# A change to a kernel

A Trainium2 kernel in raw Bass. Each change is traced through the code before it is run; then its result is given, and at the end why.

## The inputs

The reference program's inputs, by name, type and shape:

~~~text
x: float32 [4, 256, 256]
ctx_1024: float32 [4, 256, 128]
mask_BxS2_bf1: bool [4, 256]
L0_xattn_Wq: float32 [128, 128]
L0_xattn_bq: float32 [128]
L0_xattn_Wk: float32 [128, 128]
L0_xattn_bk: float32 [128]
L0_ffn_w_norm: float32 [256]
L0_ffn_w_gv: float32 [2048, 256]
L0_ffn_w_out: float32 [256, 1024]
L1_xattn_Wq: float32 [256, 2048]
L1_xattn_Wk: float32 [128, 1024]
L1_xattn_Wv: float32 [128, 1024]
L1_xattn_Wo: float32 [2048, 256]
L1_ffn_gate_w: float32 [256, 768]
L1_ffn_up_w: float32 [256, 768]
L1_ffn_down_w: float32 [768, 256]
L1_ffn_gate_scale: float32 [768]
L1_ffn_up_scale: float32 [768]
L1_ffn_down_scale: float32 [256]
~~~

## The kernel

This version passes the check below. Parts that the changes do not touch are left out, as marked.

~~~python
from contextlib import ExitStack
import concourse.bass as bass
from concourse import mybir
P = 128
F32 = mybir.dt.float32
F32R = mybir.dt.float32r
BF16 = mybir.dt.bfloat16
I32 = mybir.dt.int32
U8 = mybir.dt.uint8
ALU = mybir.AluOpType
ACT = mybir.ActivationFunctionType
AX = mybir.AxisListType
EPS = 1e-5
ROUND = 1.5 * 2.0**23
MASKED = 1e30
FP8_STEP = 1.5 * 2.0**20
FP8_LEAST = 2.0**-6
FP8_OVER = 3.4028e38 / 460.0
def xattn_ffn_kernel(nc, x, ctxT, mask, wq0T, bq, wk0T, bk, w_norm, wgvT, woutT, wq, wk, wv, wo,
                     w8, gate_scale, up_scale, down_scale, out):
    T, D = x.shape
    C = ctxT.shape[0]
    B, S = mask.shape
    NT = T // P
    TB = NT // B
    KD = D // P
    SC = S // P
    HID = woutT.shape[0]
    KH = HID // P
    HEADS = wq.shape[1] // P
    PAIRS = wk.shape[1] // P
    INNER = gate_scale.shape[1] * P
    KI = INNER // P
    TOK = TB * P
    HALF = T // 2
    TH = HALF // P
    RING = 2
    CHUNK = 1024
    EIGHTS = PAIRS // 2
    PIECE = w8.shape[1] // (B * EIGHTS)
    SCALE = float(P) ** -0.5
# ... lines 42 to 47 left out
    with ExitStack() as ctx:
        def sem(name):
            return ctx.enter_context(nc.semaphore(name))
        def tile(stack, name, shape, dt=F32):
            return stack.enter_context(nc.sbuf_tensor(name, shape, dt))
# ... lines 53 to 157 left out
        pb = ctx.enter_context(nc.psum_tensor("pb", [P, 8, 512], F32))
        def bank(n):
            return pb[:, n, :]
        def bank16(n):
            return pb[:, n, :].bitcast(BF16)
# ... lines 163 to 209 left out
        WQ_PARTS = [(k, n) for n in range(HEADS * P // CHUNK) for k in range(KD)]
        SPLITS = [(wk, wk_hi[:], wk_lo[:]), (wv, wv_hi[:], wv_lo[:])]
        SPLITS += [(wq_v[:, k, n * CHUNK:(n + 1) * CHUNK], wq_hi[:, k, n * CHUNK:(n + 1) * CHUNK],
                    wq_lo[:, k, n * CHUNK:(n + 1) * CHUNK]) for k, n in WQ_PARTS]
        EARLY_SPLITS = len(SPLITS)
        HPC = CHUNK // D
        SPLITS += [(wo_v[:, h:h + HPC, :], wo_hi[:, h:h + HPC, :], wo_lo[:, h:h + HPC, :])
                   for h in range(0, HEADS, HPC)]
        NS = len(SPLITS)
        LAST = 2
        ABS_PARTS = 6
        ctx_raw = xb[:].rearrange("p t d -> p (t d)")[:, 0:B * S]
        CTX = B * S // 2
        def ctx_part(n):
            return slice(n * CTX, (n + 1) * CTX)
        def tiles(b):
            return slice(TB * b, TB * (b + 1))
        def kv_slot(i, k_tile, v_tile):
            if i % 2 == 0:
                return k_tile[:, (i // 2 + 1) % RING, :]
            return v_tile[:, ((i + 1) // 2) % RING, :, :].rearrange("p c n -> p (c n)")
        FREE8 = 2
        FREE = 1
        def staged(n):
            return stage[:, n % 2, :]
        def landed(eng, n):
            eng.wait_ge(ld_stage[n % 2], 16 * (n // 2 + 1))
        def as_f32(ap):
            return ap.bitcast(F32)
        block = ctx.enter_context(nc.Block())
        @block.sync
        def _(sp):
# ... lines 242 to 251 left out
            for dst, src in ((gsc4, gate_scale), (usc4, up_scale)):
                sp.dma_start(dst[:], src).then_inc(ld_scales, 16)
            for n in range(NS):
                if n >= 2:
                    sp.wait_ge(split_hi, n - 1)
# ... lines 257 to 260 left out
                sp.dma_start(dst, SPLITS[n][0]).then_inc(ld_stage[n % 2], 16)
            sp.wait_ge(split_hi, NS)
            sp.wait_ge(split_lo, NS - LAST)
            sp.wait_ge(split_lo_v, LAST)
            with sp.Fori(0, B) as b:
                for q in range(EIGHTS):
# ... lines 267 to 273 left out
        def _(pool):
# ... lines 275 to 282 left out
            g.tensor_copy(identb[:], identf[:]).then_inc(ident_done, 1)
            def split(n):
                pool.wait_ge(split_hi, n + 1)
                raw, lo, hi = staged(n), SPLITS[n][2], SPLITS[n][1]
                if n >= EARLY_SPLITS:
                    raw = raw.rearrange("p (h d) -> p h d", d=D)
                g.tensor_tensor(lo, raw, as_f32(hi), ALU.subtract).then_inc(split_lo, 1)
            def power(planes, b, ve_done, rstd_done):
                pool.wait_ge(ve_done, b + 1)
                g.tensor_tensor(rstd[:, planes, tiles(b)], ve[:, planes, tiles(b)], nhalf[:, planes, tiles(b)], ALU.pow).then_inc(rstd_done, 1)
                pool.wait_ge(rstd_done, b + 1)
            def rows(dst, src, b, done):
                for t in range(TB):
                    tt = TB * b + t
                    g.tensor_scalar(dst[:, t, :], src[:, tt, :], nmean[:, tt:tt + 1], rstd[:, 0, tt:tt + 1],
                                    ALU.add, ALU.mult).then_inc(done, 1)
            def rows1(b):
                power(slice(0, 1), b, ve1_done, rstd1_done)
                if b >= 2:
                    pool.wait_ge(xnT_ps, b - 1)
                rows(xn1[:, b % 2, :, :], xa, b, xn_done)
            def probs1(b):
                pool.wait_ge(erec_done, b + 1)
                for t in range(SC):
                    g.tensor_scalar(pr[:, b % 2, t, :], pr[:, b % 2, t, :], erec[:, b, t:t + 1], 1.0,
                                    ALU.mult, ALU.mult).then_inc(norm1_done, 1)
            def base(b):
                power(slice(0, 2), b, ve2_done, rstd2_done)
                rows(xb[:, tiles(b), :], xa, b, h0_done)
                pool.wait_ge(h0_done, TB * (b + 1))
                g.tensor_tensor(xb[:, tiles(b), :], xb[:, tiles(b), :], xa[:, tiles(b), :], ALU.add).then_inc(base_done, 1)
            def quantised(b):
                pool.wait_ge(hr_done, b + 1)
                g.tensor_scalar(hq[:, b, :, :], gbuf[:, b % 2, :, :], -ROUND, 1.0, ALU.add, ALU.mult).then_inc(hq_done, 1)
            def ternary_out(n):
                pool.wait_ge(tern_clip, 4 + n + 1)
                g.tensor_scalar(wout8[:, 4 * n:4 * n + 4, :].rearrange("p k n -> p (k n)"), wraw[:, 4 + n, :], -ROUND, 1.0,
                                ALU.add, ALU.mult).then_inc(wout8_done, 1)
# ... lines 321 to 332 left out
            quantised(1)
            split(0)
            ternary_out(0)
            ternary_out(1)
            def integers(j):
                if j >= 2:
                    pool.wait_ge(uqT_ps, j - 1)
                pool.wait_ge(ur_done, j + 1)
                g.tensor_scalar(uq[:, j % 2, :], ur[:], -ROUND, 1.0, ALU.add, ALU.mult).then_inc(uq_done, 1)
            def rows3(b):
                power(slice(0, 1), b, ve3_done, rstd3_done)
                if b >= 1:
                    pool.wait_ge(xT_ps, b)
                rows(xn3, xb, b, xn3_done)
            for j in range(NT):
# ... lines 348 to 352 left out
                if j in (1, 2):
                    quantised(j + 1)
                if j + 1 < NS - LAST:
                    split(j + 1)
            rows3(B - 2)
            rows3(B - 1)
            def slots(b):
                g.tensor_copy(cs_hi[:], as_f32(ctx_hi[:, bass.ts(b, S)])).then_inc(slot_done, 1)
                g.tensor_copy(cs_lo[:], as_f32(ctx_lo[:, bass.ts(b, S)])).then_inc(slot_done, 1)
            pool.wait_ge(mask_step, 4)
            def normalise(count):
                pool.wait_ge(srec_done, count)
                pool.sem_inc(pool_passed, 1)
                for k in range(2):
                    g.tensor_scalar(sm[:, k, :], sm[:, k, :], srec[:, k:k + 1], mask_now[:, S:S + 1],
                                    ALU.mult, ALU.mult).then_inc(norm_done, 1)
# ... lines 369 to 387 left out
                        pool.wait_ge(over8_done, n + 1)
                        g.tensor_tensor(w8r[:, bass.ds(n * PIECE, PIECE)], sum8, step8, ALU.add).then_inc(w8_done, 1)
            pool.wait_ge(ve3_done, B + 1)
            g.tensor_tensor(rstd[:, 0, :], ve[:, 0, :], nhalf[:, 0, :], ALU.pow).then_inc(rstd3_done, 1)
        @block.scalar
        def _(act):
            a = nc.scalar
            def split(n):
                landed(act, n)
                raw = staged(n)
                if n >= EARLY_SPLITS:
                    raw = raw.rearrange("p (h d) -> p h d", d=D)
                a.activation(SPLITS[n][1], raw, ACT.Copy).then_inc(split_hi, 1)
            for n, w in enumerate((wq0T, wk0T)):
                act.dma_start(w0[:, n, :], w).then_inc(ld_w0, 16)
            for n, v in enumerate((bq, bk)):
                act.dma_start(bqk[:, n:n + 1], v.rearrange("(p a) -> p a", a=1)).then_inc(ld_w0, 16)
            act.wait_ge(ld_w0, 64)
            a.activation(w0_hi[:], w0[:], ACT.Copy).then_inc(w0hi_done, 1)
            for n in range(2):
                act.wait_ge(ld_ctx[n], 16)
                a.activation(ctx_hi[:, ctx_part(n)], ctx_raw[:, ctx_part(n)], ACT.Copy).then_inc(ctx_hi_done, 1)
            def sums(n):
                act.wait_ge(ld_wraw[n], 16)
                if n >= 1:
                    act.wait_ge(wabs_done, n)
                a.activation(ur[:], wraw[:, n, :], ACT.Abs, accum_out=wabs[:, n:n + 1]).then_inc(wabs_done, 1)
            def projected1(b):
                act.wait_ge(qk_ps, b + 1)
                if b >= 2:
                    act.wait_ge(e_ps, b - 1)
                for n in range(2):
                    a.activation(qk_hi[:, b % 2, n * S:(n + 1) * S], bank(4 * (b % 2))[:, n * S:(n + 1) * S], ACT.Identity,
                                 bias=bqk[:, n:n + 1]).then_inc(qk_hi_done, 1)
            def rows1(b):
                act.wait_ge(xnT_ps, b + 1)
                if b >= 2:
                    act.wait_ge(x1_ps, b - 1)
                a.activation(xnT_hi[:, b % 2, :, :].rearrange("p k t -> p (k t)"), bank(4 * (b % 2) + 1), ACT.Copy).then_inc(xnT_hi_done, 1)
            def exps1(b):
                act.wait_ge(emax_done, b + 1)
                if b >= 2:
                    act.wait_ge(aT_ps, b - 1)
                for t in range(SC):
                    a.activation(pr[:, b % 2, t, :], bank(4 * (b % 2) + 2)[:, t * S:(t + 1) * S], ACT.Exp,
                                 bias=emax[:, b, t:t + 1], accum_out=esum[:, b, t:t + 1]).then_inc(exp1_done, 1)
            def probs1(b):
                act.wait_ge(aT_ps, b + 1)
                if b >= 1:
                    act.wait_ge(x1_ps, b)
                a.activation(aT_hi[:].rearrange("p k t -> p (k t)"), bank(4 * (b % 2) + 3), ACT.Copy).then_inc(aT_hi_done, 1)
            projected1(0)
            projected1(1)
            rows1(0)
            exps1(0)
            exps1(1)
            rows1(1)
            probs1(0)
            projected1(2)
            for n in range(3):
                sums(n)
            probs1(1)
            sums(3)
            exps1(2)
            rows1(2)
            projected1(3)
            probs1(2)
            for n in range(4, ABS_PARTS):
                sums(n)
            exps1(3)
            rows1(3)
            def ternary(n):
                act.wait_ge(tern_clip, n + 1)
                a.activation(wgv8[:, n // 2, n % 2 * CHUNK:(n % 2 + 1) * CHUNK], wraw[:, n, :], ACT.Identity,
                             bias=minus_round[:]).then_inc(wgv8_done, 1)
            for n in range(2):
                ternary(n)
            probs1(3)
            for n in range(2, 4):
                ternary(n)
            split(0)
            def keys_or_values(count, i):
                act.wait_ge(kv_ps, count)
                a.activation(kv_slot(i, k_hi, v_hi), bank(7), ACT.Copy).then_inc(kv_hi_done, 1)
            for j in range(NT + 2):
                if j < NT:
                    act.wait_ge(gate_ps, j + 1)
                    if j >= 1:
                        act.wait_ge(u_done, j)
                    a.activation(sg[:], pb[:, 2:4, :].rearrange("p k n -> p (k n)"), ACT.Silu, scale=gsc[:, j:j + 1]).then_inc(silu_done, 1)
                if 1 <= j <= NT:
                    act.wait_ge(uqs_done, j)
                    if j >= 2:
                        act.wait_ge(uq_done, j - 1)
                    a.activation(ur[:], u[(j - 1) % 2], ACT.Identity, bias=plus_round[:], scale=uqs[:, j - 1:j]).then_inc(ur_done, 1)
                if j >= 2:
                    act.wait_ge(uqT_ps, j - 1)
                    if j >= 3:
                        act.wait_ge(ffn_ps, j - 2)
                    a.activation(uqT[:].rearrange("p k t -> p (k t)"), bank16(5), ACT.Copy).then_inc(uqT_done, 1)
                if j != NT:
                    split(min(j + 1, NS - 1))
                if j >= NT:
                    keys_or_values(j - NT + 1, j - NT - 2)
                if j >= 5 and j % TB == 1:
                    b = (j - 5) // TB
                    act.wait_ge(xT_ps, b + 1)
                    a.activation(xT_hi[:, :, b * TOK:(b + 1) * TOK], bank(4).rearrange("p (k t) -> p k t", k=KD), ACT.Copy).then_inc(xT_hi_done, 1)
            act.wait_ge(xT_ps, B)
            a.activation(xT_hi[:, :, (B - 1) * TOK:B * TOK], bank(4).rearrange("p (k t) -> p k t", k=KD), ACT.Copy).then_inc(xT_hi_done, 1)
            def queries(count):
                act.wait_ge(q_ps, count)
                a.activation(q_hi[:], bank(0), ACT.Copy, scale=-SCALE).then_inc(q_hi_done, 1)
            def exps(done):
                for k in range(4):
                    act.wait_ge(sm_done, done + k + 1)
                    a.activation(sm[:, k, :], sm[:, k, :], ACT.Exp, bias=smin[:, k:k + 1], scale=-1.0,
                                 accum_out=ssum[:, k:k + 1]).then_inc(exp_done, 1)
            queries(1)
            exps(0)
            with act.Fori(0, B) as b:
                for i in range(PAIRS):
                    queries(b * PAIRS + i + 2)
                    for c in range(SC):
                        act.wait_ge(pT_ps, b * (SC * PAIRS) + SC * i + c + 1)
                        a.activation(pT_hi[:, c, :], bank(3 + c), ACT.Copy).then_inc(pT_hi_done, 1)
                    keys_or_values(b * PAIRS + i + 3, i)
                    exps(b * (4 * PAIRS) + 4 * (i + 1))
                    act.wait_ge(oT_ps, b * PAIRS + i + 1)
                    a.activation(oT_hi[:, i % 2, :], bank(5), ACT.Copy).then_inc(oT_hi_done, 1)
            act.wait_ge(ld_scales, 48)
            with act.Fori(0, 2) as h:
                for k in range(KD):
                    act.wait_ge(x4T_ps, h * KD + k + 1)
                    a.activation(x4T_hi[:, k, :], bank(k), ACT.Copy).then_inc(x4T_hi_done, 1)
                for i in range(KI + 1):
                    if i < KI:
                        act.wait_ge(g4_ps, h * KI + i + 1)
                        if i >= 1:
                            act.wait_ge(fuse_done, h * KI + i)
                        a.activation(silu4[:], bank(2 + i % 2), ACT.Silu, scale=gsc4[:, i:i + 1]).then_inc(silu4_done, 1)
                    if i >= 1:
                        act.wait_ge(fuse_done, h * KI + i)
                        a.activation(f_hi[:, (i - 1) % 2, :], fuse[:], ACT.Copy).then_inc(f_hi_done, 1)
        @block.vector
        def _(dve):
            v = nc.vector
            for starts_free in (pT_lo_done, oT_lo_done, x3_done, dsc_done, y_done, w8_done):
                dve.sem_inc(starts_free, FREE)
            dve.sem_inc(sum8_done, FREE8)
            v.memset(ve[:], 1.0).then_inc(filled, 1)
            v.memset(onesf[:], 1.0).then_inc(filled, 1)
            v.memset(plus_round[:], ROUND)
            v.memset(minus_round[:], -ROUND).then_inc(filled, 1)
            for t in (ctx_hi[:, B * S:], ctx_lo[:, B * S:]):
                v.memset(as_f32(t), 0.0).then_inc(filled, 1)
            for t in (xT_hi[:, :, B * TOK:], xT_lo[:, :, B * TOK:]):
                v.memset(as_f32(t), 0.0).then_inc(filled, 1)
            dve.wait_ge(w0hi_done, 1)
            v.tensor_tensor(w0_lo[:], w0[:], as_f32(w0_hi[:]), ALU.subtract).then_inc(w0lo_done, 1)
            for n in range(2):
                dve.wait_ge(ctx_hi_done, n + 1)
                v.tensor_tensor(ctx_lo[:, ctx_part(n)], ctx_raw[:, ctx_part(n)], as_f32(ctx_hi[:, ctx_part(n)]), ALU.subtract).then_inc(ctx_lo_done, 1)
            bn_count = [0]
            def stats(src, sl):
                for t in range(sl.start, sl.stop):
                    v.bn_stats(bnst[:, t, :], src[:, t, :]).then_inc(bn_done, 1)
                bn_count[0] += sl.stop - sl.start
                dve.wait_ge(bn_done, bn_count[0])
                for t in range(sl.start, sl.stop):
                    v.bn_aggr(mv[:, t, :], bnst[:, t, :]).then_inc(mv_done, 1)
                dve.wait_ge(mv_done, bn_count[0])
                v.tensor_scalar(nmean[:, sl], mv[:, sl, 0], -1.0, None, ALU.mult)
            def stats1(b):
                dve.wait_ge(ld_x[b], 16)
                stats(xa, tiles(b))
                v.tensor_scalar(ve[:, 0, tiles(b)], mv[:, tiles(b), 1], EPS, None, ALU.add).then_inc(ve1_done, 1)
            def qk_low(b):
                dve.wait_ge(qk_hi_done, 2 * (b + 1))
                for n in range(2):
                    cols = slice(n * S, (n + 1) * S)
                    v.scalar_tensor_tensor(qk_lo[:, b % 2, cols], bank(4 * (b % 2))[:, cols], bqk[:, n:n + 1],
                                           as_f32(qk_hi[:, b % 2, cols]), ALU.add, ALU.subtract).then_inc(qk_lo_done, 1)
            def rows1_low(b):
                dve.wait_ge(xnT_hi_done, b + 1)
                v.tensor_tensor(xnT_lo[:, b % 2, :, :].rearrange("p k t -> p (k t)"), bank(4 * (b % 2) + 1),
                                as_f32(xnT_hi[:, b % 2, :, :]).rearrange("p k t -> p (k t)"), ALU.subtract).then_inc(xnT_lo_done, 1)
            def maxima1(b):
                dve.wait_ge(e_ps, b + 1)
                v.tensor_reduce(emax[:, b, :], bank(4 * (b % 2) + 2).rearrange("p (t s) -> p t s", s=S), AX.X, ALU.max,
                                negate=True).then_inc(emax_done, 1)
            def inverse1(b):
                dve.wait_ge(exp1_done, SC * (b + 1))
                v.reciprocal(erec[:, b, :], esum[:, b, :]).then_inc(erec_done, 1)
            def probs1_low(b):
                dve.wait_ge(aT_hi_done, b + 1)
                if b >= 1:
                    dve.wait_ge(x1_ps, b)
                v.tensor_tensor(aT_lo[:].rearrange("p k t -> p (k t)"), bank(4 * (b % 2) + 3),
                                as_f32(aT_hi[:]).rearrange("p k t -> p (k t)"), ALU.subtract).then_inc(aT_lo_done, 1)
            def added1(b):
                dve.wait_ge(x1_ps, b + 1)
                sl = tiles(b)
                v.tensor_tensor(xa[:, sl, :].rearrange("p t d -> p (t d)"), bank(4 * (b % 2) + 3), xa[:, sl, :].rearrange("p t d -> p (t d)"),
                                ALU.add).then_inc(x1_done, 1)
            def weight_means():
                dve.wait_ge(wsum_ps, 1)
                for n, count in enumerate((D * 2 * HID, HID * D)):
                    v.tensor_scalar(wmean[:, n:n + 1], bank(5)[:, n:n + 1], 1.0 / count, EPS, ALU.mult, ALU.max).then_inc(wmean_done, 1)
                dve.wait_ge(wmean_done, 2)
                v.reciprocal(wscale[:], wmean[:]).then_inc(wmean_done, 1)
                dve.wait_ge(wmean_done, 3)
            def ternary(n):
                w = wraw[:, n, :]
                which = n // 4
                v.tensor_scalar(w, w, wscale[:, which:which + 1], ROUND, ALU.mult, ALU.add).then_inc(tern_sum, 1)
                dve.wait_ge(tern_sum, n + 1)
                v.tensor_scalar(w, w, ROUND + 1.0, ROUND - 1.0, ALU.min, ALU.max).then_inc(tern_clip, 1)
            def centred(b):
                sl = tiles(b)
# ... lines 608 to 621 left out
            def h_next(ins):
                h_count[0] += 1
                ins.then_inc(h_step, 1)
                dve.wait_ge(h_step, h_count[0])
            def scaled(b):
                sl = tiles(b)
                dve.wait_ge(gmax_done, b + 1)
                dve.wait_ge(rstd2_done, b + 1)
                h_next(v.tensor_tensor(hmax[:, sl], hmax[:, sl], rstd[:, 1, sl], ALU.mult))
                h_next(v.tensor_scalar(hstep[:, sl], hmax[:, sl], EPS, 1.0 / 127.0, ALU.max, ALU.mult))
                h_next(v.reciprocal(hrec[:, sl], hstep[:, sl]))
                h_next(v.tensor_tensor(hqs[:, sl], hrec[:, sl], rstd[:, 1, sl], ALU.mult))
                for t in range(TB):
                    tt = TB * b + t
                    ins = v.tensor_scalar(gbuf[:, b % 2, t, :], gbuf[:, b % 2, t, :], hqs[:, tt:tt + 1], ROUND, ALU.mult, ALU.add)
                ins.then_inc(hr_done, 1)
            def transposed(b):
                v.tensor_scalar(gsc[:, tiles(b)], hstep[:, tiles(b)], wmean[:, 0:1], None, ALU.mult)
                dve.wait_ge(hqT_ps, b + 1)
                if b >= 2:
                    dve.wait_ge(value_ps, TB * (b - 1))
                v.tensor_copy(hqT[:, b % 2, :, :].rearrange("p k t -> p (k t)"), bank16(1 if b == 0 else 7)[:, 0:KD * TOK]).then_inc(hqT_done, 1)
            u_count = [0]
            def u_next(ins):
                u_count[0] += 1
                ins.then_inc(u_step, 1)
                dve.wait_ge(u_step, u_count[0])
# ... lines 649 to 655 left out
                one = slice(j, j + 1)
                u_next(v.tensor_reduce(umax[:, one], u[j % 2], AX.X, ALU.max, apply_absolute_value=True))
                u_next(v.tensor_scalar(ucl[:, one], umax[:, one], gsc[:, one], EPS, ALU.mult, ALU.max))
                u_next(v.reciprocal(urec[:, one], ucl[:, one]))
                v.tensor_scalar(uqs[:, one], urec[:, one], gsc[:, one], 127.0, ALU.mult, ALU.mult).then_inc(uqs_done, 1)
                v.tensor_scalar(osc[:, one], ucl[:, one], 1.0 / 127.0, wmean[:, 1:2], ALU.mult, ALU.mult).then_inc(osc_done, 1)
            def second(j):
                dve.wait_ge(ffn_ps, j + 1)
                dve.wait_ge(osc_done, j + 1)
                dve.wait_ge(base_done, j // TB + 1)
                v.scalar_tensor_tensor(xb[:, j, :], bank(6)[:, 0:D], osc[:, j:j + 1], xb[:, j, :], ALU.mult, ALU.add).then_inc(x2_done, 1)
            def third_stats(b):
                dve.wait_ge(x2_done, TB * (b + 1))
                stats(xb, tiles(b))
                v.tensor_scalar(ve[:, 0, tiles(b)], mv[:, tiles(b), 1], EPS, None, ALU.add).then_inc(ve3_done, 1)
            def third_low(b):
                dve.wait_ge(xT_hi_done, b + 1)
                cols = slice(b * TOK, (b + 1) * TOK)
                v.tensor_tensor(xT_lo[:, :, cols], bank(4).rearrange("p (k t) -> p k t", k=KD), as_f32(xT_hi[:, :, cols]),
                                ALU.subtract).then_inc(xT_lo_done, 1)
            def mask_values():
                dve.wait_ge(ld_mask, 16)
                v.tensor_reduce(mask_all[:, 0:B, S], mask_all[:, 0:B, 0:S], AX.X, ALU.max).then_inc(mask_step, 1)
                dve.wait_ge(mask_step, 1)
                v.tensor_scalar(mask_all[:, 0:B, 0:S], mask_all[:, 0:B, 0:S], -MASKED, MASKED, ALU.mult, ALU.add).then_inc(mask_step, 1)
                v.memset(mask_all[:, B, :], 0.0).then_inc(mask_step, 2)
            def split_low(n):
                dve.wait_ge(split_hi, n + 1)
                v.tensor_tensor(SPLITS[n][2], staged(n).rearrange("p (h d) -> p h d", d=D), as_f32(SPLITS[n][1]), ALU.subtract).then_inc(split_lo_v, 1)
            def kv_low(count, i):
                dve.wait_ge(kv_hi_done, count)
                v.tensor_tensor(kv_slot(i, k_lo, v_lo), bank(7), as_f32(kv_slot(i, k_hi, v_hi)), ALU.subtract).then_inc(kv_lo_done, 1)
            def first_slots():
                v.tensor_copy(cs_hi[:], as_f32(ctx_hi[:, 0:S])).then_inc(slot_done, 1)
                v.tensor_copy(cs_lo[:], as_f32(ctx_lo[:, 0:S])).then_inc(slot_done, 1)
                dve.wait_ge(mask_step, 4)
                v.tensor_copy(mask_now[:], mask_all[:, 0, :]).then_inc(maskslot_done, 1)
            stats1(0)
            stats1(1)
            qk_low(0)
            qk_low(1)
            maxima1(0)
            maxima1(1)
            rows1_low(0)
            inverse1(0)
            rows1_low(1)
            inverse1(1)
            stats1(2)
            probs1_low(0)
            qk_low(2)
            added1(0)
            probs1_low(1)
            stats1(3)
            maxima1(2)
            added1(1)
            inverse1(2)
            rows1_low(2)
            qk_low(3)
            probs1_low(2)
            centred(0)
            maxima1(3)
            dve.wait_ge(wabs_done, ABS_PARTS)
            v.tensor_reduce(wpart[:, 0:1], wabs[:, 0:4], AX.X, ALU.add).then_inc(wpart_done, 1)
            v.tensor_reduce(wpart[:, 1:2], wabs[:, 4:6], AX.X, ALU.add).then_inc(wpart_done, 1)
            added1(2)
            scaled(0)
            inverse1(3)
            weight_means()
            ternary(0)
            ternary(1)
            rows1_low(3)
            transposed(0)
            ternary(2)
            ternary(3)
            probs1_low(3)
            centred(1)
            added1(3)
            scaled(1)
            hidden(0)
            ternary(4)
            ternary(5)
            for j in range(1, NT + 2):
                if j < NT:
                    hidden(j)
                if j >= 2:
                    second(j - 2)
                if j % TB == 1 and j + 1 < NT:
                    transposed(j // TB + 1)
                if 2 <= j <= 3:
                    scaled(j)
                if j <= 2:
                    centred(j + 1)
                if j >= 3 and j % TB == 1:
                    third_stats((j - 3) // TB)
                if j == 5:
                    mask_values()
                if j >= 5 and j % TB == 1:
                    third_low((j - 5) // TB)
                if j == NT - 2:
                    first_slots()
                if j == NT - 1 or j == NT + 1:
                    split_low(NS - LAST + (j - NT + 1) // 2)
                if j >= NT:
                    kv_low(j - NT + 1, j - NT - 2)
            third_low(B - 1)
            def q_low(count):
                dve.wait_ge(q_hi_done, count)
                v.scalar_tensor_tensor(q_lo[:], bank(0), -SCALE, as_f32(q_hi[:]), ALU.mult, ALU.subtract).then_inc(q_lo_done, 1)
            def masked(heads_done, mask_count):
                for k in range(4):
                    if k == 0:
                        dve.wait_ge(maskslot_done, mask_count)
                    if k % 2 == 0:
                        dve.wait_ge(s_ps, heads_done + k // 2 + 1)
                        dve.sem_inc(dve_passed, 1)
                    v.tensor_tensor_reduce(out=sm[:, k, :], in0=bank(1 + k // 2)[:, (k % 2) * S:(k % 2 + 1) * S],
                                           in1=mask_now[:, 0:S], scale=1.0, scalar=3.0e38, op0=ALU.add, op1=ALU.min,
                                           accum_out=smin[:, k:k + 1]).then_inc(sm_done, 1)
            def normalise(exps_before, sums_inverted):
                for h in range(2):
                    two = slice(2 * h, 2 * h + 2)
                    dve.wait_ge(exp_done, exps_before + 2 * (h + 1))
                    v.reciprocal(srec[:, two], ssum[:, two]).then_inc(srec_done, 1)
                dve.wait_ge(srec_done, sums_inverted)
                for k in (2, 3):
                    v.tensor_scalar(sm[:, k, :], sm[:, k, :], srec[:, k:k + 1], mask_now[:, S:S + 1],
                                    ALU.mult, ALU.mult).then_inc(norm_v_done, 1)
            q_low(1)
            masked(0, 1)
            normalise(0, 2)
            with dve.Fori(0, B) as b:
                for i in range(PAIRS):
                    q_low(b * PAIRS + i + 2)
                    for c in range(SC):
                        dve.wait_ge(pT_hi_done, b * (SC * PAIRS) + SC * i + c + 1)
                        v.tensor_tensor(pT_lo[:, c, :], bank(3 + c), as_f32(pT_hi[:, c, :]), ALU.subtract).then_inc(pT_lo_done, 1)
                    kv_low(b * PAIRS + i + 3, i)
                    masked(b * (2 * PAIRS) + 2 * (i + 1), b + (2 if i == PAIRS - 1 else 1))
                    normalise(b * (4 * PAIRS) + 4 * (i + 1), b * (2 * PAIRS) + 2 * (i + 2))
                    dve.wait_ge(oT_hi_done, b * PAIRS + i + 1)
                    v.tensor_tensor(oT_lo[:, i % 2, :], bank(5), as_f32(oT_hi[:, i % 2, :]), ALU.subtract).then_inc(oT_lo_done, 1)
                    n = b * EIGHTS + i // 2
                    if i % 2 == 0:
                        dve.wait_ge(ld_eight[i // 2 % 2], b * (16 * EIGHTS // 2) + 16 * (i // 4 + 1))
                        dve.wait_ge(w8_done, n + FREE)
                        v.tensor_scalar(step8.bitcast(I32), stage[:, i // 2 % 2, 0:PIECE].bitcast(I32), 0x7F800000, None,
                                        ALU.bitwise_and).then_inc(exp8_done, 1)
                        dve.wait_ge(exp8_done, n + 1)
                        v.tensor_scalar(step8, step8, FP8_LEAST, FP8_STEP, ALU.max, ALU.mult).then_inc(step8_done, 1)
                    else:
                        dve.wait_ge(near8_done, n + 1)
                        v.tensor_scalar(step8, sum8, FP8_OVER, 0.0, ALU.mult, ALU.mult).then_inc(over8_done, 1)
                dve.wait_ge(attn_ps, b + 1)
                rows = xb[:, bass.ts(b, TB), :]
                v.tensor_tensor(rows, bank(6).rearrange("p (t d) -> p t d", d=D), rows, ALU.add).then_inc(x3_done, 1)
            dve.wait_ge(x3_done, B + FREE)
            stats(xb, slice(0, NT))
            v.tensor_scalar(ve[:, 0, :], mv[:, :, 1], EPS, None, ALU.add).then_inc(ve3_done, 1)
            dve.wait_ge(rstd3_done, B + 1)
            dve.wait_ge(ld_scales, 48)
            with dve.Fori(0, 2) as h:
                dve.wait_ge(y_done, h * 2 + FREE)
                for t in range(TH):
                    v.tensor_scalar(xn4[:, t, :], xb[:, h * TH + t, :], mv[:, h * TH + t, 0:1], rstd[:, 0, bass.ds(h * TH + t, 1)],
                                    ALU.subtract, ALU.mult).then_inc(xn4_done, 1)
                for k in range(KD):
                    dve.wait_ge(x4T_hi_done, h * KD + k + 1)
                    v.tensor_tensor(x4T_lo[:, k, :], bank(k), as_f32(x4T_hi[:, k, :]), ALU.subtract).then_inc(x4T_lo_done, 1)
                for i in range(KI):
                    dve.wait_ge(silu4_done, h * KI + i + 1)
                    dve.wait_ge(u4_ps, h * KI + i + 1)
                    if i >= 1:
                        dve.wait_ge(f_hi_done, h * KI + i)
                        dve.wait_ge(f_lo_done, h * KI + i)
                    v.scalar_tensor_tensor(fuse[:], bank(4 + i % 2), usc4[:, i:i + 1], silu4[:], ALU.mult, ALU.mult).then_inc(fuse_done, 1)
                    dve.wait_ge(f_hi_done, h * KI + i + 1)
                    v.tensor_tensor(f_lo[:, i % 2, :], fuse[:], as_f32(f_hi[:, i % 2, :]), ALU.subtract).then_inc(f_lo_done, 1)
                dve.wait_ge(down_ps, h + 1)
                for n in range(2):
                    y = pb[:, 6 + n, :].rearrange("p (t d) -> p t d", d=D)
                    v.tensor_tensor(xn4[:, 2 * n:2 * n + 2, :], y, dsc4[:].rearrange("p (a d) -> p a d", a=1).broadcast_to([P, 2, D]), ALU.mult).then_inc(dsc_done, 1)
                dve.wait_ge(dsc_done, h * 2 + 2 + FREE)
                for n in range(2):
                    rows = xb[:, bass.ds(h * TH + 2 * n, 2), :]
                    v.tensor_tensor(rows, xn4[:, 2 * n:2 * n + 2, :], rows, ALU.add).then_inc(y_done, 1)
        @block.tensor
        def _(pe):
            t_ = nc.tensor
            def product(dst, terms, start=True, stop=True, check=False):
                last = None
                n = len(terms) * 3
                k = 0
                for lh, ll, rh, rl in terms:
                    for a_, b_ in ((lh, rh), (lh, rl), (ll, rh)):
                        last = t_.matmul(dst, a_, b_, start=start and k == 0, stop=stop and k == n - 1,
                                         skip_group_check=check)
                        k += 1
                return last
            def project1(b):
                cols = slice(b * S, (b + 1) * S)
                if b >= 2:
                    pe.wait_ge(qk_lo_done, 2 * (b - 1))
                    pe.wait_ge(ctx_lo_done, 2)
                for n in range(2):
                    last = product(bank(4 * (b % 2))[:, n * S:(n + 1) * S],
                                   [(w0_hi[:, n, :], w0_lo[:, n, :], ctx_hi[:, cols], ctx_lo[:, cols])])
                last.then_inc(qk_ps, 1)
            def rows1(b):
                pe.wait_ge(xn_done, TB * (b + 1))
                if b >= 2:
                    pe.wait_ge(xnT_lo_done, b - 1)
                for k in range(KD):
                    for t in range(TB):
                        last = t_.transpose(bank(4 * (b % 2) + 1)[:, k * TOK + t * P:k * TOK + (t + 1) * P],
                                            xn1[:, b % 2, t, k * P:(k + 1) * P], identf[:])
                last.then_inc(xnT_ps, 1)
            def energy(b):
                pe.wait_ge(qk_lo_done, 2 * (b + 1))
                if b >= 2:
                    pe.wait_ge(exp1_done, SC * (b - 1))
                z = b % 2
                for t in range(SC):
                    q = slice(t * P, (t + 1) * P)
                    last = product(bank(4 * z + 2)[:, t * S:(t + 1) * S],
                                   [(qk_hi[:, z, q], qk_lo[:, z, q], qk_hi[:, z, S:], qk_lo[:, z, S:])])
                last.then_inc(e_ps, 1)
            def probs(b):
                pe.wait_ge(norm1_done, SC * (b + 1))
                if b >= 2:
                    pe.wait_ge(x1_done, b - 1)
                for k in range(SC):
                    for t in range(SC):
                        last = t_.transpose(bank(4 * (b % 2) + 3)[:, k * S + t * P:k * S + (t + 1) * P],
                                            pr[:, b % 2, t, k * P:(k + 1) * P], identf[:])
                last.then_inc(aT_ps, 1)
            def mix(b):
                pe.wait_ge(aT_lo_done, b + 1)
                pe.wait_ge(xnT_lo_done, b + 1)
                z = b % 2
                for t in range(TB):
                    rows = slice(t * P, (t + 1) * P)
                    last = product(bank(4 * z + 3)[:, t * D:(t + 1) * D],
                                   [(xnT_hi[:, z, k, rows], xnT_lo[:, z, k, rows], aT_hi[:, k, :], aT_lo[:, k, :])
                                    for k in range(KD)])
                last.then_inc(x1_ps, 1)
# ... lines 901 to 913 left out
            def gate_value(j):
                b, t = divmod(j, TB)
                pe.wait_ge(hqT_done, b + 1)
                if j == 0:
                    pe.wait_ge(wgv8_done, 4)
                    pe.wait_ge(x1_done, B - 1)
                for first, sem_free, done in ((2, silu_done, gate_ps), (0, u_done, value_ps)):
                    if j >= 1:
                        pe.wait_ge(sem_free, j)
                    col = HID if first == 2 else 0
                    for n in range(2):
                        for k in range(KD):
                            last = t_.matmul(bank(first + n), hqT[:, b % 2, k, t * P:(t + 1) * P],
                                             wgv8[:, k, col + n * 512:col + (n + 1) * 512], start=k == 0, stop=k == KD - 1)
                    last.then_inc(done, 1)
            def hidden(j):
                pe.wait_ge(uq_done, j + 1)
                if j >= 1:
                    pe.wait_ge(uqT_done, j)
                for k in range(KH):
                    last = t_.transpose(bank16(5)[:, k * P:(k + 1) * P], uq[:, j % 2, k * P:(k + 1) * P], identb[:])
                last.then_inc(uqT_ps, 1)
            def ffn_out(j):
                pe.wait_ge(uqT_done, j + 1)
                if j == 0:
                    pe.wait_ge(wout8_done, 2)
                if j >= 1:
                    pe.wait_ge(x2_done, j)
                for k in range(KH):
                    last = t_.matmul(bank(6)[:, 0:D], uqT[:, k, :], wout8[:, k, :], start=k == 0, stop=k == KH - 1)
                last.then_inc(ffn_ps, 1)
            def rows3(b):
                pe.wait_ge(xn3_done, TB * (b + 1))
                if b >= 1:
                    pe.wait_ge(xT_lo_done, b)
                for k in range(KD):
                    for t in range(TB):
                        last = t_.transpose(bank(4)[:, k * TOK + t * P:k * TOK + (t + 1) * P],
                                            xn3[:, t, k * P:(k + 1) * P], identf[:])
                last.then_inc(xT_ps, 1)
            def keys_values(i, free, slots):
                pe.wait_ge(slot_done, slots)
                if free is not None:
                    pe.wait_ge(kv_lo_done, free)
                    pe.wait_ge(kv_hi_done, free)
                if i % 2 == 0:
                    for n in range(2):
                        pair = (i + 2 + n) % PAIRS
                        cols = slice(pair * P, (pair + 1) * P)
                        last = product(bank(7)[:, n * S:(n + 1) * S], [(wk_hi[:, cols], wk_lo[:, cols], cs_hi[:], cs_lo[:])])
                else:
                    pair = (i + 1) % PAIRS
                    cols = slice(pair * P, (pair + 2) * P)
                    for c in range(SC):
                        rows = slice(c * P, (c + 1) * P)
                        last = product(bank(7)[:, c * 2 * P:(c + 1) * 2 * P],
                                       [(cs_hi[:, rows], cs_lo[:, rows], wv_hi[:, cols], wv_lo[:, cols])])
                last.then_inc(kv_ps, 1)
            pe.wait_ge(w0lo_done, 1)
            pe.wait_ge(ctx_lo_done, 1)
            project1(0)
            project1(1)
            energy(0)
            pe.wait_ge(ident_done, 2)
            rows1(0)
            energy(1)
            rows1(1)
            probs(0)
            project1(2)
            mix(0)
            probs(1)
            energy(2)
            mix(1)
            rows1(2)
            project1(3)
            probs(2)
            energy(3)
            mix(2)
            pe.wait_ge(wpart_done, 2)
            pe.wait_ge(filled, 4)
            pe.wait_ge(xnT_lo_done, 2)
            t_.matmul(bank(5)[:, 0:2], onesf[:], wpart[:], start=True, stop=True).then_inc(wsum_ps, 1)
            pe.wait_ge(wmean_done, 2)
            rows1(3)
            integers(0)
            probs(3)
            mix(3)
            gate_value(0)
            gate_value(1)
            integers(1)
            for j in range(2, NT + 2):
                if j < NT:
                    gate_value(j)
                hidden(j - 2)
                ffn_out(j - 2)
                if j % TB == 0 and j + TB < NT:
                    integers(j // TB + 1)
                if j == NT:
                    pe.wait_ge(split_lo, 2)
                    keys_values(-2, None, 2)
                if j == NT + 1:
                    keys_values(-1, 1, 2)
                if j >= 5 and j % TB == 1:
                    rows3((j - 5) // TB)
            rows3(B - 1)
            def queries(i, b, free):
                if free is not None:
                    pe.wait_ge(q_lo_done, free)
                    pe.wait_ge(q_hi_done, free)
                tok = bass.ts(b, TOK)
                for h in range(2):
                    cols = slice((2 * i + h) * P, (2 * i + h + 1) * P)
                    last = product(bank(0)[:, h * TOK:(h + 1) * TOK],
                                   [(wq_hi[:, k, cols], wq_lo[:, k, cols], xT_hi[:, k, tok], xT_lo[:, k, tok]) for k in range(KD)])
                last.then_inc(q_ps, 1)
            def scores(i, q_count, free):
                slot, keys = (i // 2) % RING, slice(i % 2 * S, (i % 2 + 1) * S)
                pe.wait_ge(q_lo_done, q_count)
                pe.wait_ge(q_hi_done, q_count)
                if free is not None:
                    pe.wait_ge(sm_done, free)
                for h in range(2):
                    for t in range(TB):
                        rows = slice(h * TOK + t * P, h * TOK + (t + 1) * P)
                        last = product(bank(1 + h)[:, t * S:(t + 1) * S],
                                       [(q_hi[:, rows], q_lo[:, rows], k_hi[:, slot, keys], k_lo[:, slot, keys])])
                    last.then_inc(s_ps, 1)
            def attn_out(i, count):
                pe.wait_ge(oT_hi_done, count)
                pe.wait_ge(oT_lo_done, count + FREE)
                for h in range(2):
                    for t in range(TB):
                        rows = slice(h * TOK + t * P, h * TOK + (t + 1) * P)
                        head = 2 * i + h
                        last = product(bank(6)[:, t * D:(t + 1) * D],
                                       [(oT_hi[:, i % 2, rows], oT_lo[:, i % 2, rows], wo_hi[:, head, :], wo_lo[:, head, :])],
                                       start=head == 0 and t == 0, stop=head == HEADS - 1, check=True)
                return last
            pe.wait_ge(split_lo_v, LAST)
            pe.wait_ge(split_lo, NS - LAST)
            pe.wait_ge(filled, 8)
            pe.wait_ge(xT_lo_done, B)
            queries(0, 0, None)
            scores(0, 1, None)
            with pe.Fori(0, B) as b:
                for i in range(PAIRS):
                    g0 = b * PAIRS + i
                    queries((i + 1) % PAIRS, b + (i + 1) // PAIRS, g0 + 1)
                    for c in range(SC):
                        if c == 0:
                            pe.wait_ge(norm_done, b * (2 * PAIRS) + 2 * (i + 1))
                            pe.wait_ge(norm_v_done, b * (2 * PAIRS) + 2 * (i + 1))
                            pe.wait_ge(pT_lo_done, b * (SC * PAIRS) + SC * i + FREE)
                        for k in range(4):
                            last = t_.transpose(bank(3 + c)[:, k * P:(k + 1) * P], sm[:, k, c * P:(c + 1) * P], identf[:])
                        last.then_inc(pT_ps, 1)
                    keys_values(i, g0 + 2, b * 2 + (4 if i + 2 >= PAIRS else 2))
                    scores((i + 1) % PAIRS, g0 + 2, b * (4 * PAIRS) + 4 * (i + 1))
                    for c in range(SC):
                        pe.wait_ge(pT_hi_done, b * (SC * PAIRS) + SC * i + c + 1)
                        pe.wait_ge(pT_lo_done, b * (SC * PAIRS) + SC * i + c + 1 + FREE)
                        if c == 0:
                            pe.wait_ge(oT_lo_done, g0 + FREE)
                        slot, vals = (i // 2) % RING, slice(i % 2 * P, (i % 2 + 1) * P)
                        last = product(bank(5), [(v_hi[:, slot, c, vals], v_lo[:, slot, c, vals], pT_hi[:, c, :], pT_lo[:, c, :])],
                                       start=c == 0, stop=c == SC - 1)
                    last.then_inc(oT_ps, 1)
                    if i == 1:
                        pe.wait_ge(x3_done, b + FREE)
                    if i >= 1:
                        attn_out(i - 1, g0)
                attn_out(PAIRS - 1, b * PAIRS + PAIRS).then_inc(attn_ps, 1)
            pe.wait_ge(sm_done, 4 * (B * PAIRS + 1))
            pe.wait_ge(kv_lo_done, B * PAIRS + 2)
            pe.wait_ge(x3_done, B + FREE)
            pe.wait_ge(w8_done, B * EIGHTS + FREE)
            with pe.Fori(0, 2) as h:
                pe.wait_ge(xn4_done, (h + 1) * TH)
                for k in range(KD):
                    for t in range(TH):
                        last = t_.transpose(bank(k)[:, t * P:(t + 1) * P], xn4[:, t, k * P:(k + 1) * P], identf[:])
                    last.then_inc(x4T_ps, 1)
                pe.wait_ge(x4T_hi_done, (h + 1) * KD)
                pe.wait_ge(x4T_lo_done, (h + 1) * KD)
                for i in range(KI + 1):
                    if i < KI:
                        cols = slice(i * P, (i + 1) * P)
                        for w8, first, free, done in ((gate8, 2, silu4_done, g4_ps), (up8, 4, fuse_done, u4_ps)):
                            if i >= 2:
                                pe.wait_ge(free, h * KI + i - 1)
                            n = 0
                            for k in range(KD):
                                for part in (x4T_hi, x4T_lo):
                                    last = t_.matmul(bank(first + i % 2), w8[:, k, cols], part[:, k, :], start=n == 0, stop=n == 2 * KD - 1)
                                    n += 1
                            last.then_inc(done, 1)
                    if i >= 1:
                        pe.wait_ge(f_lo_done, h * KI + i)
                        if i == 1:
                            pe.wait_ge(dsc_done, h * 2 + FREE)
                        for t in range(TH):
                            for part in (f_hi, f_lo):
                                last = t_.matmul(bank(6 + t // 2)[:, (t % 2) * D:(t % 2 + 1) * D], part[:, (i - 1) % 2, t * P:(t + 1) * P],
                                                 down8[:, i - 1, :], start=i == 1 and t % 2 == 0 and part is f_hi,
                                                 stop=i == KI and part is f_lo, skip_group_check=True)
                last.then_inc(down_ps, 1)
_ORDER = ["x", "ctxT", "mask", "wq0T", "bq", "wk0T", "bk", "w_norm", "wgvT", "woutT", "wq", "wk", "wv", "wo",
          "w8", "gate_scale", "up_scale", "down_scale"]
def kernel(**inputs):
# ... lines 1123 to 1126 left out
    def arr(name):
        return np.asarray(inputs[name])
    def rows_of(w):
        return w.reshape(-1, 128, w.shape[1]).transpose(1, 0, 2).reshape(128, -1)
# ... lines 1131 to 1147 left out
    for name in _ORDER:
        a = np.ascontiguousarray(host[name])
        arrays[f"in_{name}"] = a
        args.append(nc.dram_tensor(f"in_{name}", a.shape, mb.dt.from_np(a.dtype), kind="ExternalInput").ap())
    out = nc.dram_tensor("out", arrays["in_x"].shape, mb.dt.float32, kind="ExternalOutput").ap()
# ... lines 1153 to 1156 left out
~~~

## The check

Each version is built for the chip and then run in the instruction-level simulator with its race detector on. The run must end, and the outputs must be finite and agree with the reference within bounds. A version can fail by a data race, a semaphore race, a deadlock, NaN or inf, wrong values, a read of memory that it has not written, or a refusal by the build. The simulator fills memory that was never written with NaN and refuses most reads of bytes that still belong to an earlier tile. The race detector takes semaphore waits and drains, with what follows from them, as order. Queue order serves between TensorE's matmuls and transposes, except in the row-tile case below; on another engine it does not order a compute instruction's write after an earlier compute instruction's read, whatever the distance. It also counts as data races, when nothing orders them, two engines on one PSUM bank and 32-partition quadrant, reads included; two matmuls from different row tiles of one tiling mode into one bank and quadrant; and two Pool instructions in which different Q7 cores both read or both write the same 16 partitions, the cores being counted from each operand's start partition. A wait on an engine's compute instruction covers its earlier compute instructions. Most reads of SBUF or PSUM bytes last written under another tensor's name are refused, padding included.

## Change 1, to the kernel above

~~~diff
--- before.py
+++ after.py
@@ -485,14 +485,16 @@
                     if j >= 3:
                         act.wait_ge(ffn_ps, j - 2)
                     a.activation(uqT[:].rearrange("p k t -> p (k t)"), bank16(5), ACT.Copy).then_inc(uqT_done, 1)
-                if j != NT:
-                    split(min(j + 1, NS - 1))
-                if j >= NT:
-                    keys_or_values(j - NT + 1, j - NT - 2)
+                if j + 1 < NS - 1:
+                    split(j + 1)
+                if j == NT + 1:
+                    keys_or_values(1, -2)
                 if j >= 5 and j % TB == 1:
                     b = (j - 5) // TB
                     act.wait_ge(xT_ps, b + 1)
                     a.activation(xT_hi[:, :, b * TOK:(b + 1) * TOK], bank(4).rearrange("p (k t) -> p k t", k=KD), ACT.Copy).then_inc(xT_hi_done, 1)
+            split(NS - 1)
+            keys_or_values(2, -1)
             act.wait_ge(xT_ps, B)
             a.activation(xT_hi[:, :, (B - 1) * TOK:B * TOK], bank(4).rearrange("p (k t) -> p k t", k=KD), ACT.Copy).then_inc(xT_hi_done, 1)
             def queries(count):
@@ -753,10 +755,11 @@
                     third_low((j - 5) // TB)
                 if j == NT - 2:
                     first_slots()
-                if j == NT - 1 or j == NT + 1:
-                    split_low(NS - LAST + (j - NT + 1) // 2)
-                if j >= NT:
-                    kv_low(j - NT + 1, j - NT - 2)
+                if j == NT - 1:
+                    split_low(NS - LAST)
+            kv_low(1, -2)
+            split_low(NS - 1)
+            kv_low(2, -1)
             third_low(B - 1)
             def q_low(count):
                 dve.wait_ge(q_hi_done, count)
~~~

### Trace

1. The diff, hunk by hunk.
   - ACT loop: `split(min(j + 1, NS - 1))` under `j != NT` becomes `split(j + 1)` under `j + 1 < NS - 1`. This touches stage slots, the hi planes and `split_hi`.
   - ACT loop: `keys_or_values` ran at j = NT and NT+1. Only `keys_or_values(1, -2)` stays, at j = NT+1. It touches bank 7, `kv_ps` and `kv_hi_done`.
   - ACT after the loop: `split(NS - 1)` and `keys_or_values(2, -1)`, before the last `xT_hi` copy.
   - DVE loop: `split_low(NS - LAST)` stays at j = NT-1, while `split_low(NS - 1)` and both `kv_low` calls leave the loop.
   - DVE after the loop: `kv_low(1, -2)`, `split_low(NS - 1)`, `kv_low(2, -1)`, then `third_low(B - 1)`. These touch `kv_lo_done`, `split_lo_v` and bank 7.

2. Sizes. The straight-line calls `stats1(0)` to `stats1(3)` and `third_low(B - 1)` give B = 4. A transposed bank holds KD*TOK columns, 512, and `bank(6)` is split into TB rows of D. With D = 256 this gives KD = 2, TOK = 256, TB = 2 and NT = 8. Both loops end at j = 9. For NS, the old ACT calls ran n = 0, then 1..8 for j = 0..7, then min(10, NS-1) at j = 9. Each n must be split once for the totals to hold, so NS = 10. This agrees with 2 + 4 + 4 at HEADS = 16, HPC = 4.

3. Does ACT still split every chunk once, in order? The new guard is j + 1 < 9, so j = 0..7 gives n = 1..8, and n = 9 follows the loop. With the early `split(0)` that makes ten increments of `split_hi` in the order 0..9. The waits `split_hi, n + 1` on Pool and DVE keep their meaning. The SP load of chunk n waits for `split_hi` n-1, so chunk 9 needs 8 and is issued during the loop. This part closes.

4. Arguments. The old calls were (1, -2) at j = 8 and (2, -1) at j = 9. The new ones carry the same pairs on both engines. `kv_slot(-2)` uses `k_tile[:, 0, :]` and `kv_slot(-1)` uses `v_tile[:, 0]`, as before. `split_low(8)` and `split_low(9)` also match the old values from `NS - LAST + (j - NT + 1) // 2`. No operand changes shape or memory.

5. Bank 7. PE writes it in `keys_values(-2, None, 2)` at j = 8, and again in `keys_values(-1, 1, 2)` at j = 9. The second call first has `pe.wait_ge(kv_lo_done, free)` and `pe.wait_ge(kv_hi_done, free)` with free = 1. ACT reads behind `kv_ps`, and DVE behind `kv_hi_done`. A late reader therefore cannot be overtaken by the second product, and the three engines remain ordered on the bank. The price is that PE now stops at j = 9 until the moved DVE read has run. Question: can DVE reach that read?

6. PE at j = 9, in program order: `hidden(7)`, `ffn_out(7)`, `keys_values(-1, 1, 2)`, then `rows3((9 - 5) // 2)`, which is `rows3(2)`. The earlier calls were `rows3(0)` at j = 5 and `rows3(1)` at j = 7. So when PE stands at `keys_values(-1, 1, 2)`, `xT_ps` is 2.

7. Inputs that PE needs before that point. `hidden(7)` needs `uq_done` 8, fed by ACT's `ur` at j = 8 and then Pool's `integers(7)`. `ffn_out(7)` needs `uqT_done` 8 from ACT's j = 9, and `x2_done` 7 from DVE's `second(6)` at j = 8. None of these stands behind a moved call, so PE gets as far as the wait.

8. ACT at j = 9: `uqT` for the last tile, no split, then `keys_or_values(1, -2)`. Its `kv_ps` 1 comes from PE's j = 8, so `kv_hi_done` reaches 1. Next come b = 2, `act.wait_ge(xT_ps, b + 1)`, which needs 3, and the copy that raises `xT_hi_done` to 3. The needed `xT_ps` 3 comes only from `rows3(2)`.

9. DVE at j = 9: `second(7)` needs `ffn_ps` 8, which PE gives before its stop. `third_stats(3)` needs `x2_done` 8, just made. Then `if j >= 5 and j % TB == 1` holds, so `third_low(2)` runs `dve.wait_ge(xT_hi_done, b + 1)` with value 3. Only after it does the loop end and `kv_low(1, -2)` make the first increment of `kv_lo_done`.

10. The chain closed:
    - PE waits for `kv_lo_done` ≥ 1 ahead of `rows3(2)`.
    - DVE's `kv_low(1, -2)` stands behind `third_low(2)`, which waits for `xT_hi_done` ≥ 3.
    - ACT's third `xT_hi` copy waits for `xT_ps` ≥ 3.
    - `xT_ps` ≥ 3 comes from PE's `rows3(2)`, behind PE's own wait.

    Could a starting credit open it? The `starts_free` tuple lists `pT_lo_done, oT_lo_done, x3_done, dsc_done, y_done, w8_done`. Neither `kv_lo_done` nor `xT_hi_done` is in it, and `FREE8` goes to `sum8_done`. The only other `kv_low` calls are in the later `Fori`. No increment breaks the ring.

11. The old order as a contrast: `kv_low(1, -2)` ran at DVE's j = 8, before `third_low(2)`. It needed `kv_hi_done` 1 from ACT's j = 8 and `kv_ps` 1 from PE's j = 8. PE's j = 9 wait was thus met without `rows3(2)`. Moving only the second pair past `third_low(2)` would not form the ring, because PE first waits for `kv_lo_done` 2 in the attention loop. The first pair is the one that matters.

12. Remaining places. `split_low(9)` waits for `split_hi` 10 from ACT's `split(9)` after the loop, where neither engine blocks the other. Bodies left out (`centred`, part of `hidden`, PE's `integers`) contain none of the printed ring's calls, and the verdict does not need them. Before the stop, no access lost a wait: stage slot 1 holds chunk 9 until both of its readers come, and the hi and lo planes are written once.

13. Weighing. No race or illegal operand is seen before the stop. The ring PE → DVE → ACT → PE depends only on program order within each engine and on semaphore thresholds, so every schedule meets it. The forecast is that the run will stop with PE at `kv_lo_done`, DVE at `xT_hi_done` and ACT at `xT_ps`: a deadlock.

Verdict before the run: it deadlocks (chance of passing: 2 in 100).

### Result

The version deadlocked.

~~~text
DeadlockException: Deadlock detected!
simulate(): machine quiescent with 26 timeline(s) still parked — deadlock:
  core 0 I-1451: parked on SemWait { wait: SyncWait { sync_type: semaphore, id: 188, ant_name: Some("xT_hi_done"), wait_mode: sem_ge_imm, wait_value: Some(3), wait_reg: None }, receive_overhead_ns: 7 }
  core 0 I-2480: parked on SemWait { wait: SyncWait { sync_type: semaphore, id: 198, ant_name: Some("kv_lo_done"), wait_mode: sem_ge_imm, wait_value: Some(1), wait_reg: None }, receive_overhead_ns: 12 }
  core 0 I-311: parked on SemWait { wait: SyncWait { sync_type: semaphore, id: 187, ant_name: Some("xT_ps"), wait_mode: sem_ge_imm, wait_value: Some(3), wait_reg: None }, receive_overhead_ns: 35 }
[cut]
~~~

## Trying a fix

Step 10 already names the ring. The message matches it: DVE at `xT_hi_done` 3 (I-1451), PE at `kv_lo_done` 1 (I-2480), and a wait for `xT_ps` 3 (I-311). Only moving `kv_low(1, -2)` behind `third_low(2)` closes it; with PE's order as it stands, that call must precede it.

~~~diff
--- before.py
+++ after.py
@@ -752,4 +752,6 @@
                 if j == 5:
                     mask_values()
+                if j == NT + 1:
+                    kv_low(1, -2)
                 if j >= 5 and j % TB == 1:
                     third_low((j - 5) // TB)
@@ -758,5 +760,4 @@
                 if j == NT - 1:
                     split_low(NS - LAST)
-            kv_low(1, -2)
             split_low(NS - 1)
             kv_low(2, -1)
~~~

At j = 9, ACT raises `kv_hi_done` to 1 before its `xT_ps` wait, so DVE can raise `kv_lo_done` and release PE's second product and `rows3(2)`. The later pair follows `kv_ps` 2, which no longer depends on it. Counts, operands and bank waits stay the same. The remaining risk is an omitted SP wait around chunk 9, or a second fault hidden by the deadlock; both look unlikely. Chance of passing: 94 in 100.

The patched version passed the check.

The run confirms that the deadlock is gone and that no fault was hidden behind it in the simulator; the patched version was not run on a chip. The patch cures the fault. `kv_low(1, -2)` still runs one pass later than before the change, now in DVE's j = 9, after `third_stats(3)`. What is given up is its place behind the loop and behind `third_low(2)`. The second pair and `split_low(NS - 1)` stay moved, as does ACT's part.

## Why change 1 failed

The deciding rule comes from the code and the message: an engine's stream passes a wait only once its threshold is met, so an increment placed behind a wait cannot help to meet it. Before the change `kv_low(1, -2)` ran at DVE's j = 8, ahead of `third_low(2)`, and that order protected the PE lines. A chip would be harmed as well (not run): the Trainium skill, in "Debugging Trainium Hangs", lists an unsatisfiable set of semaphore waits as a cause of hangs.

The trace in hindsight. The forecast was right. Step 9 decided it, by placing `third_low(2)` ahead of `kv_low(1, -2)`, and step 10 closed the ring. Three places went beyond the printed lines: step 3 has chunk 9 issued during the loop although SP's lines 257 to 260 are left out, which the ring does not need; step 12 says that the left-out bodies "contain none of the printed ring's calls", and step 7 takes Pool's `integers(7)` from a loop whose calls are partly left out. The message settles the last two for the ring, since the wait for `kv_lo_done` 1 was reached and stayed parked. Step 2 took D = 256 as given; it agrees with four `wgv8` parts indexed `n // 2`, which make KD = 2. The patched version bears out step 11's view that the first pair is the one that matters: there the second pair stays behind `third_low(2)`, and the run passed.

To carry over. When an instruction whose increment another engine waits for, such as a read that frees a PSUM bank, is moved later on its engine, list the waits that now stand before it, and check that none needs, directly or through further engines, work that is issued after a wait for that increment.
